# Causal mask of the SSD decay block moved into the PSUM accumulation, with the score and B-transpose evacuations merged and small buffer and ordering edits

A Trainium2 kernel in raw Bass, reviewed for correctness before it was run.

## The reference

~~~python
import numpy as np
import jax
import jax.numpy as jnp
def _softmax(x, axis=-1):
    return jax.nn.softmax(x, axis=axis)
def _gelu(x):
    return jax.nn.gelu(x, approximate=True)
def _silu(x):
    return jax.nn.silu(x)
def _sigmoid(x):
    return jax.nn.sigmoid(x)
def _layernorm(x, axis=-1, eps=1e-05):
    m = jnp.mean(x, axis=axis, keepdims=True)
    v = jnp.var(x, axis=axis, keepdims=True)
    return (x - m) / jnp.sqrt(v + eps)
def _scatter_add(tgt, idx, src, axis=0):
    return tgt.at[idx].add(src)
def _segment_sum(src, seg, n):
    return jax.ops.segment_sum(src, seg, n)
kernel_name = 'mk_adaln_d1_jaxref_r4_6833bc'
def setup_inputs(seed: int=0):
    np.random.seed(seed)
    _w = jnp.asarray
    def _L0_attn_setup():
        import jax, jax.numpy as jnp
        import numpy as np
        D_MODEL = 256
        D_STATE = 128
        D_CONV = 4
        HEADDIM = 64
        EXPAND = 2
        NGROUPS = 1
        CHUNK = 64
        D_INNER = EXPAND * D_MODEL
        NHEADS = D_INNER // HEADDIM
        CONV_DIM = D_INNER + 2 * NGROUPS * D_STATE
        D_IN_PROJ = 2 * D_INNER + 2 * NGROUPS * D_STATE + NHEADS
        EPS = 1e-05
        def _causal_dwconv(x, w, b):
            xp = jnp.pad(x, ((0, 0), (D_CONV - 1, 0), (0, 0))).transpose(0, 2, 1)
            y = jax.lax.conv_general_dilated(xp, w[:, None, :], window_strides=(1,), padding='VALID', dimension_numbers=('NCH', 'OIH', 'NCH'), feature_group_count=w.shape[0])
            return y.transpose(0, 2, 1) + b
        def _ssd(x, dt, A, Bm, Cm):
            b, l, h, p = x.shape
            g, n = (Bm.shape[2], Bm.shape[3])
            nc = l // CHUNK
            xc = x.reshape(b, nc, CHUNK, h, p)
            dtc = dt.reshape(b, nc, CHUNK, h)
            Bc = jnp.repeat(Bm.reshape(b, nc, CHUNK, g, n), h // g, axis=3)
            Cc = jnp.repeat(Cm.reshape(b, nc, CHUNK, g, n), h // g, axis=3)
            dA = dtc * A
            dA_cs = jnp.cumsum(dA, axis=2)
            xt = xc * dtc[..., None]
            diff = dA_cs[:, :, :, None, :] - dA_cs[:, :, None, :, :]
            causal = jnp.tril(jnp.ones((CHUNK, CHUNK), bool))[None, None, :, :, None]
            Lmat = jnp.where(causal, jnp.exp(diff), 0.0)
            scores = jnp.einsum('bcihn,bcjhn->bcijh', Cc, Bc) * Lmat
            y_diag = jnp.einsum('bcijh,bcjhp->bcihp', scores, xt)
            decay_states = jnp.exp(dA_cs[:, :, -1:, :] - dA_cs)
            states = jnp.einsum('bcjhn,bcjh,bcjhp->bchpn', Bc, decay_states, xt)
            chunk_decay = jnp.exp(dA_cs[:, :, -1, :])
            def step(s_prev, inp):
                cd, st = inp
                return (cd[:, :, None, None] * s_prev + st, s_prev)
            init = jnp.zeros((b, h, p, n), x.dtype)
            _, prev_states = jax.lax.scan(step, init, (jnp.moveaxis(chunk_decay, 1, 0), jnp.moveaxis(states, 1, 0)))
            prev_states = jnp.moveaxis(prev_states, 0, 1)
            y_off = jnp.einsum('bcihn,bcih,bchpn->bcihp', Cc, jnp.exp(dA_cs), prev_states)
            return (y_diag + y_off).reshape(b, l, h, p)
        key = jax.random.key(seed)
        ks = jax.random.split(key, 9)
        B, L = (1, 1024)
        hidden_states = jax.random.normal(ks[0], (B, L, D_MODEL), jnp.float32)
        W_in = jax.random.normal(ks[1], (D_MODEL, D_IN_PROJ), jnp.float32) * D_MODEL ** (-0.5)
        conv_w = jax.random.normal(ks[2], (CONV_DIM, D_CONV), jnp.float32) * D_CONV ** (-0.5)
        conv_b = jnp.zeros((CONV_DIM,), jnp.float32)
        dt = jnp.exp(jax.random.uniform(ks[3], (NHEADS,), jnp.float32) * (np.log(0.1) - np.log(0.001)) + np.log(0.001))
        dt_bias = dt + jnp.log(-jnp.expm1(-dt))
        A_log = jnp.log(jax.random.uniform(ks[4], (NHEADS,), jnp.float32) * 15.0 + 1.0)
        D = jax.random.normal(ks[5], (NHEADS,), jnp.float32)
        norm_w = jnp.ones((D_INNER,), jnp.float32)
        W_out = jax.random.normal(ks[6], (D_INNER, D_MODEL), jnp.float32) * D_INNER ** (-0.5)
        return {'hidden_states': hidden_states, 'W_in': W_in, 'conv_w': conv_w, 'conv_b': conv_b, 'dt_bias': dt_bias, 'A_log': A_log, 'D': D, 'norm_w': norm_w, 'W_out': W_out}
    _L0_attn_in = _L0_attn_setup()
    def _L0_ffn_setup():
        import jax, jax.numpy as jnp
        import numpy as np
        THRESHOLD = 0.1
        key = jax.random.key(seed)
        k1, k2, k3 = jax.random.split(key, 3)
        B, S, D, E = (4, 1024, 256, 8)
        inputs = jax.random.normal(k1, (B, S, D), dtype=jnp.float32)
        gate_w = jax.random.normal(k2, (D, E), dtype=jnp.float32) * 0.02
        gate_b = jnp.zeros((E,), dtype=jnp.float32)
        expert_w = jax.random.normal(k3, (E, D, D), dtype=jnp.float32) * 0.02
        expert_b = jnp.zeros((E, D), dtype=jnp.float32)
        return {'inputs': inputs, 'gate_w': gate_w, 'gate_b': gate_b, 'expert_w': expert_w, 'expert_b': expert_b}
    _L0_ffn_in = _L0_ffn_setup()
    _L0_c = _w((lambda *s: np.random.randn(*s).astype(np.float32) * 0.05)(8, 256))
    _L0_wmod = _w((lambda *s: np.random.randn(*s).astype(np.float32) * 0.05)(256, 6 * 256) * 256 ** (-0.5))
    _d = {'L0_attn_hidden_states': _L0_attn_in['hidden_states'], 'L0_attn_W_in': _L0_attn_in['W_in'], 'L0_attn_conv_w': _L0_attn_in['conv_w'], 'L0_attn_conv_b': _L0_attn_in['conv_b'], 'L0_attn_dt_bias': _L0_attn_in['dt_bias'], 'L0_attn_A_log': _L0_attn_in['A_log'], 'L0_attn_D': _L0_attn_in['D'], 'L0_attn_norm_w': _L0_attn_in['norm_w'], 'L0_attn_W_out': _L0_attn_in['W_out'], 'L0_ffn_gate_w': _L0_ffn_in['gate_w'], 'L0_ffn_gate_b': _L0_ffn_in['gate_b'], 'L0_ffn_expert_w': _L0_ffn_in['expert_w'], 'L0_ffn_expert_b': _L0_ffn_in['expert_b'], 'L0_c': _L0_c, 'L0_wmod': _L0_wmod}
    _x0 = _d['L0_attn_hidden_states']
    _d['L0_attn_hidden_states'] = jax.random.normal(jax.random.fold_in(jax.random.key(seed), 1), (8, 2048, 256), dtype=_x0.dtype)
    del _x0
    return _d
def reference(L0_attn_hidden_states, L0_attn_W_in, L0_attn_conv_w, L0_attn_conv_b, L0_attn_dt_bias, L0_attn_A_log, L0_attn_D, L0_attn_norm_w, L0_attn_W_out, L0_ffn_gate_w, L0_ffn_gate_b, L0_ffn_expert_w, L0_ffn_expert_b, L0_c, L0_wmod):
    def _L0_attn_ref(hidden_states, W_in, conv_w, conv_b, dt_bias, A_log, D, norm_w, W_out):
        import jax, jax.numpy as jnp
        import numpy as np
        D_MODEL = 256
        D_STATE = 128
        D_CONV = 4
        HEADDIM = 64
        EXPAND = 2
        NGROUPS = 1
        CHUNK = 64
        D_INNER = EXPAND * D_MODEL
        NHEADS = D_INNER // HEADDIM
        CONV_DIM = D_INNER + 2 * NGROUPS * D_STATE
        D_IN_PROJ = 2 * D_INNER + 2 * NGROUPS * D_STATE + NHEADS
        EPS = 1e-05
        def _causal_dwconv(x, w, b):
            xp = jnp.pad(x, ((0, 0), (D_CONV - 1, 0), (0, 0))).transpose(0, 2, 1)
            y = jax.lax.conv_general_dilated(xp, w[:, None, :], window_strides=(1,), padding='VALID', dimension_numbers=('NCH', 'OIH', 'NCH'), feature_group_count=w.shape[0])
            return y.transpose(0, 2, 1) + b
        def _ssd(x, dt, A, Bm, Cm):
            b, l, h, p = x.shape
            g, n = (Bm.shape[2], Bm.shape[3])
            nc = l // CHUNK
            xc = x.reshape(b, nc, CHUNK, h, p)
            dtc = dt.reshape(b, nc, CHUNK, h)
            Bc = jnp.repeat(Bm.reshape(b, nc, CHUNK, g, n), h // g, axis=3)
            Cc = jnp.repeat(Cm.reshape(b, nc, CHUNK, g, n), h // g, axis=3)
            dA = dtc * A
            dA_cs = jnp.cumsum(dA, axis=2)
            xt = xc * dtc[..., None]
            diff = dA_cs[:, :, :, None, :] - dA_cs[:, :, None, :, :]
            causal = jnp.tril(jnp.ones((CHUNK, CHUNK), bool))[None, None, :, :, None]
            Lmat = jnp.where(causal, jnp.exp(diff), 0.0)
            scores = jnp.einsum('bcihn,bcjhn->bcijh', Cc, Bc) * Lmat
            y_diag = jnp.einsum('bcijh,bcjhp->bcihp', scores, xt)
            decay_states = jnp.exp(dA_cs[:, :, -1:, :] - dA_cs)
            states = jnp.einsum('bcjhn,bcjh,bcjhp->bchpn', Bc, decay_states, xt)
            chunk_decay = jnp.exp(dA_cs[:, :, -1, :])
            def step(s_prev, inp):
                cd, st = inp
                return (cd[:, :, None, None] * s_prev + st, s_prev)
            init = jnp.zeros((b, h, p, n), x.dtype)
            _, prev_states = jax.lax.scan(step, init, (jnp.moveaxis(chunk_decay, 1, 0), jnp.moveaxis(states, 1, 0)))
            prev_states = jnp.moveaxis(prev_states, 0, 1)
            y_off = jnp.einsum('bcihn,bcih,bchpn->bcihp', Cc, jnp.exp(dA_cs), prev_states)
            return (y_diag + y_off).reshape(b, l, h, p)
        b, l, _ = hidden_states.shape
        zxbcdt = hidden_states @ W_in
        z = zxbcdt[..., :D_INNER]
        xBC = zxbcdt[..., D_INNER:D_INNER + CONV_DIM]
        dt = zxbcdt[..., D_INNER + CONV_DIM:]
        xBC = jax.nn.silu(_causal_dwconv(xBC, conv_w, conv_b))
        x = xBC[..., :D_INNER].reshape(b, l, NHEADS, HEADDIM)
        Bm = xBC[..., D_INNER:D_INNER + NGROUPS * D_STATE].reshape(b, l, NGROUPS, D_STATE)
        Cm = xBC[..., D_INNER + NGROUPS * D_STATE:].reshape(b, l, NGROUPS, D_STATE)
        dt = jax.nn.softplus(dt + dt_bias)
        A = -jnp.exp(A_log)
        y = _ssd(x, dt, A, Bm, Cm) + x * D[None, None, :, None]
        y = y.reshape(b, l, D_INNER)
        y = y * jax.nn.silu(z)
        y = y * jax.lax.rsqrt(jnp.mean(y * y, axis=-1, keepdims=True) + EPS) * norm_w
        return y @ W_out
    def _L0_ffn_ref(inputs, gate_w, gate_b, expert_w, expert_b):
        import jax, jax.numpy as jnp
        import numpy as np
        THRESHOLD = 0.1
        d = inputs.shape[-1]
        x = inputs.reshape(-1, d)
        gate_logits = jax.nn.softmax(x @ gate_w + gate_b, axis=-1)
        selected = (gate_logits >= THRESHOLD).astype(x.dtype)
        weights = gate_logits * selected
        wsum = jnp.sum(weights, axis=-1, keepdims=True)
        weights = weights / jnp.where(wsum == 0, jnp.ones_like(wsum), wsum)
        E = expert_w.shape[0]
        out = jnp.zeros((x.shape[0], expert_w.shape[-1]), dtype=x.dtype)
        for e in range(E):
            out = out + weights[:, e:e + 1] * (x @ expert_w[e] + expert_b[e])
        return out.reshape(*inputs.shape[:-1], out.shape[-1])
    x = L0_attn_hidden_states
    mod = (_silu(L0_c) @ L0_wmod).reshape(L0_c.shape[0], 6, 1, -1)
    sa, ca, ga, sb, cb, gb = (mod[:, 0], mod[:, 1], mod[:, 2], mod[:, 3], mod[:, 4], mod[:, 5])
    ga = (2 * (ga >= 0) - 1) * jnp.maximum(jnp.abs(ga), 0.25)
    gb = (2 * (gb >= 0) - 1) * jnp.maximum(jnp.abs(gb), 0.25)
    h = _layernorm(x, axis=-1) * (1 + ca) + sa
    x = x + ga * _L0_attn_ref(h, L0_attn_W_in, L0_attn_conv_w, L0_attn_conv_b, L0_attn_dt_bias, L0_attn_A_log, L0_attn_D, L0_attn_norm_w, L0_attn_W_out)
    h = _layernorm(x, axis=-1) * (1 + cb) + sb
    x = x + gb * _L0_ffn_ref(h, L0_ffn_gate_w, L0_ffn_gate_b, L0_ffn_expert_w, L0_ffn_expert_b)
    return x
_drawn_inputs = setup_inputs
def setup_inputs(seed=0):
    import zlib
    import numpy as np
    out = dict(_drawn_inputs(seed))
    spreads = {'L0_attn_conv_b': (0.0, 0.1),
     'L0_attn_norm_w': (1.0, 0.2),
     'L0_ffn_gate_b': (0.0, 0.755),
     'L0_ffn_expert_b': (0.0, 0.735)}
    factors = {'L0_ffn_gate_w': 2.794}
    for name, (base, spread) in spreads.items():
        noise = np.random.default_rng([zlib.crc32(name.encode()), seed]).standard_normal(out[name].shape)
        drawn = base * np.exp(spread * noise) if base else spread * noise
        out[name] = jnp.asarray(drawn.astype(out[name].dtype))
    for name, factor in factors.items():
        out[name] = (out[name] * factor).astype(out[name].dtype)
    return out
~~~

## The kernel before

This version produced NaN or inf:

~~~text
NonfiniteError: dt.float32@pd1_set+256:[[512, 128], [1, 128]]_acted has 1481 nonfinite elements, 9.039306640625%
~~~

Parts that the change does not touch are left out, as marked.

~~~python
from contextlib import ExitStack
import numpy as np
import concourse.bass as bass
from concourse import mybir
ALU = mybir.AluOpType
ACT = mybir.ActivationFunctionType
AX = mybir.AxisListType
F32 = mybir.dt.float32
F32R = mybir.dt.float32r
BF16 = mybir.dt.bfloat16
P = 128
class Stage:
    def __init__(self, sem, runs, steps):
        self.sem = sem
        self.runs = runs
        self.n = len(steps)
        self.at = {name: i + 1 for i, name in enumerate(steps)}
        assert len(self.at) == self.n
        self.said = 0
    def done(self, name, instruction):
        assert self.at[name] == self.said % self.n + 1, (name, self.said)
        self.said += 1
# ... lines 23 to 26 left out
def adaln_mamba_moe(nc, x_in, w_in, conv_w, conv_b, dt_bias, a_log, d_skip, norm_w, w_out,
                    gate_w, gate_b, exp_w, exp_b, c_in, w_mod, out):
    NB, L, DM = x_in.shape
    DI = w_out.shape[0]
    NH = a_log.shape[0]
    HD = DI // NH
    CD = conv_w.shape[0]
    TAPS = conv_w.shape[1]
    NS = (CD - DI) // 2
    NE = gate_w.shape[1]
    KT = DM // P
    FT = CD // P
    XT = DI // P
    T = 4
    GT = T * P
    NG = NB * L // GT
    NTILE = NG * T
    GPB = L // GT
    H = TAPS - 1
    EPS = 1e-5
    THRESHOLD = 0.1
    BIG = 3e38
    assert NS == P and DI == 512 and DM == 256 and GPB == 4 and NG % 2 == 0 and FT == 6
    ZH = DI // 2
    ZD = ZH + NH
    CX = DI + NH
    WC = CX + CD
    EC = NE + NE * DM
    x_tok = x_in.rearrange("b l d -> (b l) d")
    out_tok = out.rearrange("b l d -> (b l) d")
    with ExitStack() as ctx:
        def sb(name, shape, dt=F32):
            return ctx.enter_context(nc.sbuf_tensor(name, shape, dt))
        def bank(name):
            return ctx.enter_context(nc.psum_tensor(name, [P, 512], F32))
        def sem(name):
            return ctx.enter_context(nc.semaphore(name))
        pa = [bank("pa0"), bank("pa1")]
        pd = [bank("pd0"), bank("pd1")]
        px = bank("px")
        py = bank("py")
        pe_ = [bank("pe0"), bank("pe1")]
        ident = sb("ident", [P, P])
        identb = sb("identb", [P, P], BF16)
        tri = sb("tri", [P, P])
        sel = sb("sel", [3 * NH, NH, P], BF16)
        neghalf = sb("neghalf", [P, T])
        eps = sb("eps", [P, T])
        w_hi = sb("w_hi", [P, KT, WC], F32R)
        w_lo = sb("w_lo", [P, KT, WC], F32R)
        e_hi = sb("e_hi", [P, KT, EC], F32R)
        e_lo = sb("e_lo", [P, KT, EC], F32R)
        wo = sb("wo", [P, XT, DM])
        eb = sb("eb", [NE, DM])
        gb_rep = sb("gb_rep", [P, NE])
        cw = sb("cw", [P, FT, TAPS])
        cb = sb("cb", [P, FT])
        nw = sb("nw", [P, XT])
        a_rep = sb("a_rep", [P, NH])
        dtb_rep = sb("dtb_rep", [P, NH])
        d_rep = sb("d_rep", [P, NH])
        cT = sb("cT", [P, KT, NB])
        thc = sb("thc", [P, KT, NB])
        hc = sb("hc", [P, KT, NB])
        scT = sb("scT", [P, KT, NB])
        expa = sb("expa", [P, NH])
        modT = sb("modT", [P, NB, 4, KT])
        par1 = sb("par1", [P, 2, KT])
        par2 = sb("par2", [P, 2, KT])
        gates = sb("gates", [P, NB, 2, DM])
        xin = sb("xin", [P, T, DM])
        xres = sb("xres", [P, T, DM])
# ... lines 99 to 105 left out
        raw = sb("raw", [P, 2, H + GT])
        hist = sb("hist", [P, 2, FT, H])
        acc = sb("acc", [P, 2, GT])
        th = sb("th", [P, 2, GT])
# ... lines 110 to 117 left out
        sp1 = sb("sp1", [P, T, NH])
        dt = sb("dt", [P, 2, T, NH])
        dA = sb("dA", [P, T, NH])
        e3in = sb("e3in", [P, 3, T, NH])
        e3 = sb("e3", [P, 2, 3, T, NH])
        ncs = sb("ncs", [P, 2, T, NH])
        r1 = sb("r1", [P, T, NH])
        parts = sb("parts", [P, T, 3, NH], BF16)
        csT = sb("csT", [3 * NH, 2, T, P], BF16)
        gs = sb("gs", [P, P])
        bt = sb("bt", [P, P])
        xt = sb("xt", [P, DI])
        xdt = sb("xdt", [P, DI])
        xs = sb("xs", [P, DI])
        lm = sb("lm", [P, NH, P])
        mm = sb("mm", [P, NH, P])
        gsgn, gabs = lm[0:NB, 0:NH // 2].rearrange("p a n -> p (a n)"), lm[0:NB, NH // 2:].rearrange("p a n -> p (a n)")
        grow = mm[0:NB, 0:NH // 2].rearrange("p a n -> p (a n)")
        zero_or_s = sb("zero_or_s", [P, 2, DI])
        s_even = sb("s_even", [P, DI])
        sres = sb("sres", [P, DI])
        y4 = sb("y4", [P, 2, DI])
        ysq = sb("ysq", [P, DI], BF16)
        ssq = sb("ssq", [P, 2])
# ... lines 142 to 160 left out
        wgT = sb("wgT", [NE, P])
        eacc = sb("eacc", [P, 2, DM])
        ex = sb("ex", [P, 4, DM])
        outb = sb("outb", [P, 2, DM])
        s_ld = sem("s_ld")
        s_xin = [sem(f"s_xin{t}") for t in range(T)]
        s_xres = [sem(f"s_xres{t}") for t in range(T)]
        s_out = [sem("s_out0"), sem("s_out1")]
        POOL0 = Stage(sem("pool_0"), 1, ["z_ident", "ident", "identb", "o_tri", "tri",
                                         "z_sel", "sel0", "sel1", "sel2", "neghalf", "eps", "szero", "hist"])
        ACT0 = Stage(sem("act_0"), 1, ["thc", "expa"] + [f"g{b}" for b in range(NB)])
        PE0 = Stage(sem("pe_0"), 1, ["grow", "mod"] + [f"g{b}" for b in range(NB)])
        DVE0 = Stage(sem("dve_0"), 1,
                     ["hc", "scT", "sgn", "abs", "max", "grow"] + [f"m{j}{k}" for j in range(4) for k in range(KT)]
                     + ["cw", "cb", "a_rep"] + [f"w{i}{x}" for i in range(4) for x in ("hi", "lo")]
                     + [f"wo{k}" for k in range(XT)] + ["ghi", "ehi", "glo", "elo"])
        PEN = Stage(sem("pe_n"), NTILE, ["hT"])
        ACTN = Stage(sem("act_n"), NTILE, ["h0", "h1"])
        DVEN = Stage(sem("dve_n"), NTILE, ["st", "par", "mv", "xn", "hi"])
        POOLN = Stage(sem("pool_n"), NTILE, ["ve", "rstd", "lo"])
        PEA = Stage(sem("pe_a"), NG, ["z0", "z1", "ft5", "z2", "z3", "ft4", "cs", "ft0", "ft1", "csT", "ft2", "ft3"])
        ACTA = Stage(sem("act_a"), NG,
                     ["tz0a", "tz0b", "tz1a", "tz1b", "raw5", "acc5", "th5"]
                     + ["tz2a", "tz2b", "tz3a", "tz3b", "u", "ln", "raw4", "acc4", "th4"]
                     + ["raw0", "acc0", "e3", "raw1", "acc1", "csT", "th0", "th1"]
                     + ["raw2", "acc2", "raw3", "acc3", "th2", "th3"])
        def conv_steps(f):
            return [f"halo{f}", f"tap{f}a", f"tap{f}b", f"tap{f}c", f"hist{f}"]
        DVEA = Stage(sem("dve_a"), NG,
                     ["gz0a", "gz0b", "dtb0", "gz1a", "gz1b", "dtb1"] + conv_steps(5) + ["silu5"]
                     + ["gz2a", "gz2b", "dtb2", "gz3a", "gz3b", "dtb3", "nabs", "w1", "nc1", "sp1", "dt", "dA"]
                     + conv_steps(4) + ["silu4"]
                     + ["cs", "dcs", "ncs", "p0", "r1", "p1", "p2"]
                     + conv_steps(0) + ["silu0"] + conv_steps(1) + ["silu1"]
                     + conv_steps(2) + ["silu2"] + conv_steps(3) + ["silu3"])
        PEB = Stage(sem("pe_b"), NTILE, ["D", "G", "xT", "yoff", "ydiag", "state"])
        ACTB = Stage(sem("act_b"), NTILE, ["bt"] + [f"L{h}" for h in range(4)] + ["xt"] + [f"L{h}" for h in range(4, NH)] + ["sq"])
        DVEB = Stage(sem("dve_b"), NTILE, ["gs", "M", "y1", "y3", "y4", "S"])
        DVES = Stage(sem("dve_s"), NG // 2, ["sres"])
        POOLB = Stage(sem("pool_b"), NTILE, ["xdt", "xs", "scd", "xd", "y2"])
        PEC = Stage(sem("pe_c1"), NTILE, ["yT", "wout", "h2T"])
        ACTC = Stage(sem("act_c1"), NTILE, ["yT", "h0", "h1"])
        DVEC = Stage(sem("dve_c1"), NTILE, ["o1", "st", "par", "mv", "xn", "hi"])
        POOLC = Stage(sem("pool_c1"), NTILE, ["ms", "rs", "x2", "ve", "rstd", "lo"])
        PEE = Stage(sem("pe_e"), NTILE, ["e0", "e1", "e2", "wT", "e3", "e4"])
        ACTE = Stage(sem("act_e"), NTILE, ["exp", "ex3", "ex4", "wT", "ex5", "ex6"])
        DVEE = Stage(sem("dve_e"), NTILE, ["lg", "max", "rsum", "rp", "pr", "wsel", "rw", "rz", "rr", "wg",
                                           "acc0", "acc1", "acc2", "acc7", "bias"])
        POOLE = Stage(sem("pool_e"), NTILE, ["a34", "a56", "a3456", "all", "og", "out"])
# ... lines 210 to 214 left out
        stage_g = xres[:, 0, 0:KT * NE].rearrange("p (k n) -> p k n", k=KT)
        all_ones = tri[:, P - 1:P].to_broadcast([P, P])
        def rep(ap, n, w):
            return ap[:, None, :].to_broadcast([P, n, w])
        def spread(ap, n, w):
# ... lines 220 to 276 left out
        BANK = {"ft5": 0, "ft4": 0, "cs": 0, "ft0": 1, "ft1": 0, "csT": 1, "ft2": 0, "ft3": 1}
        HT_BANK = [1, 1, 1, 0]
        FTS = [5, 4, 0, 1, 2, 3]
        def turn(f):
            return FTS.index(f) % 2
        def two_back(eng, stage, step, f, g):
            i = FTS.index(f)
            stage.after(eng, f"{step}{FTS[(i - 2) % FT]}", g if i >= 2 else g - 1)
        POOL_ORDER = [("rs", 1), ("a56", 3), ("all", 3), ("n_rstd", -8), ("xdt", 0), ("xs", 0), ("scd", 0), ("og", 3),
                      ("out", 3), ("x2", 1), ("xd", 0), ("rstd", 1), ("y2", 0), ("a34", 2), ("lo", 1), ("n_lo", -8)]
        PE_ORDER = [("D", 0), ("G", 0), ("xT", 0), ("yT", 1), "a", ("e0", 2), ("wout", 1), ("yoff", 0), "a", ("e1", 2),
                    ("ydiag", 0), ("e2", 2), ("state", 0), "a*", ("h2T", 1), ("hT", -8), ("e3", 2), ("e4", 2)]
        ACT_ORDER = [("bt", 0), ("L03", 0), ("xt", 0), ("yT", 1), ("L47", 0), "a", ("exp", 2), "a", "a", ("ex34", 2), "a",
                     ("h2", 1), ("n_h", -8), ("wT", 2), "a*", ("sq", 0), ("ex56", 2)]
        DVE_ORDER = [("n_st", -8), ("sres", 0), ("gs", 0), "a", ("soft1", 2), ("M", 0), ("soft2", 2), "a", ("soft3", 2), ("o1", 1),
                     ("y1", 0), "a", ("st", 1), "a", ("mv", 1), ("acc12", 2), ("n_xn", -8), "a", ("xn", 1), ("y3", 0),
                     ("y4", 0), ("S", 0), ("hi", 1), ("n_hi", -8), "a*", ("acc7", 2), ("bias", 2)]
        block = ctx.enter_context(nc.Block())
        loads = []
        def load(dst, src):
            loads.append((dst, src))
        wv = w_in.rearrange("(k p) n -> p k n", p=P)
        for k in range(KT):
            load(cT[:, k], c_in[:, k * P:(k + 1) * P].rearrange("b p -> p b"))
        for dst, src in ((gb_rep, gate_b), (a_rep, a_log), (dtb_rep, dt_bias), (d_rep, d_skip)):
            load(dst[:], src.rearrange("(o n) -> o n", o=1).to_broadcast([P, src.shape[0]]))
# ... lines 303 to 314 left out
        LOADED = 16 * len(loads)
        @block.sync
        def _(sp):
# ... lines 318 to 338 left out
            for o in s_out:
                sp.wait_ge(o, 16 * NTILE // 2)
        @block.gpsimd
        def _(pool):
            D0 = POOL0.done
            def own(name):
                POOL0.after(pool, name, 0)
            D0("z_ident", pool.memset(ident[:], 0.0))
            own("z_ident")
            D0("ident", pool.affine_select(out=ident[:], in_=ident[:], compare_op=ALU.not_equal, fill=1.0,
                                           base=0, pattern=[[-1, P]], channel_multiplier=1))
            own("ident")
            D0("identb", pool.tensor_copy(identb[:], ident[:]))
            D0("o_tri", pool.memset(tri[:], 1.0))
            own("o_tri")
            D0("tri", pool.affine_select(out=tri[:], in_=tri[:], compare_op=ALU.is_ge, fill=0.0,
                                         base=0, pattern=[[1, P]], channel_multiplier=-1))
            D0("z_sel", pool.memset(sel[:], 0.0))
            own("z_sel")
            for part in range(3):
                D0(f"sel{part}", pool.affine_select(out=sel[:], in_=sel[:], compare_op=ALU.not_equal, fill=1.0,
                                                    base=-part * NH, pattern=[[-1, NH], [0, P]], channel_multiplier=1))
                own(f"sel{part}")
            D0("neghalf", pool.memset(neghalf[:], -0.5))
            D0("eps", pool.memset(eps[:], EPS))
            D0("szero", pool.memset(zero_or_s[:], 0.0))
            D0("hist", pool.memset(hist[:], 0.0))
            own("eps")
            def n_rstd(pool, x):
                DVEN.after(pool, "mv", x.n)
                POOLN.after(pool, "rstd", x.n - 1)
                POOLN.done("ve", pool.tensor_tensor(ve1[:], mv1[:, 1:2], eps[:, 0:1], ALU.add))
                POOLN.after(pool, "ve", x.n)
                DVEN.after(pool, "xn", x.n - 1)
                POOLN.done("rstd", pool.tensor_tensor(rstd1[:], ve1[:], neghalf[:, 0:1], ALU.pow))
            def n_lo(pool, x):
                DVEN.after(pool, "hi", x.n)
# ... lines 376 to 431 left out
            def e_all(pool, x):
                DVEE.after(pool, "bias", x.n)
                POOLE.after(pool, "a3456", x.n)
                POOLE.done("all", pool.tensor_tensor(ex[:, 0], ex[:, 0], eacc[:, 0], ALU.add))
            def e_og(pool, x):
                if isinstance(x.n, int):
                    POOLE.after(pool, "all", x.n)
                POOLE.done("og", pool.tensor_tensor(ex[:, 0], ex[:, 0], gate_of(x.batch, 1), ALU.mult))
            def e_out(pool, x):
                POOLE.after(pool, "og", x.n)
                if not isinstance(x.n, int) or x.n >= 2:
                    pool.wait_ge(s_out[x.t % 2], 8 * (x.n - x.t % 2))
                POOLE.done("out", pool.tensor_tensor(outb[:, x.t % 2], ex[:, 0], x2[:, x.t % 2], ALU.add))
            run(pool, POOL_ORDER,
                {"n_rstd": n_rstd, "n_lo": n_lo, "xdt": xdt_, "xs": xs_, "xd": xd_, "scd": scd_, "y2": y2_, "rs": c_rs,
                 "x2": c_x2, "rstd": c_rstd, "lo": c_lo, "a34": e_34, "a56": e_56, "all": e_all, "og": e_og, "out": e_out}, [[]] * T)
        @block.scalar
        def _(act):
            act.wait_ge(s_ld, LOADED)
            ACT0.done("thc", act.activation(thc[:], cT[:], ACT.Tanh, scale=0.5))
            ACT0.done("expa", act.activation(expa[:], a_rep[:], ACT.Exp))
            for b in range(NB):
                PE0.after(act, f"g{b}", 0)
                ACT0.done(f"g{b}", act.activation(gates[:, b].rearrange("p a n -> p (a n)"), pe_[b % 2][:], ACT.Copy))
            def n_h(act, x):
                PEN.after(act, "hT", x.n)
                DVEN.after(act, "hi", x.n - 2)
                POOLN.after(act, "lo", x.n - 2)
                for k in range(KT):
                    ACTN.done(f"h{k}", act.activation(hf[:, x.t % 2, k], pa[HT_BANK[x.t]][:, k * P:(k + 1) * P], ACT.Identity,
                                                      bias=par1[:, 0, k:k + 1], scale=par1[:, 1, k:k + 1]))
            def z(i):
                def piece(act, x):
                    PEA.after(act, f"z{i}", x.g)
                    if i == 0:
                        DVEB.after(act, "y4", T * (x.g - 2) + T - 1)
                    for half in range(2):
                        ACTA.done(f"tz{i}{'ab'[half]}", act.activation(
# ... lines 470 to 481 left out
            def tanh(f):
                def piece(act, x):
                    DVEA.after(act, f"tap{f}c", x.g)
                    ACTA.done(f"th{f}", act.activation(th[:, turn(f)], acc[:, turn(f)], ACT.Tanh))
                return piece
            def exp_u(act, x):
# ... lines 488 to 493 left out
                ACTA.done("ln", act.activation(lnw[:], w1[:], ACT.Ln))
            def decays(act, x):
                DVEA.after(act, "dcs", x.g)
                ACTA.done("e3", act.activation(e3[:, x.q], e3in[:], ACT.Exp))
            def cs_rows(act, x):
                PEA.after(act, "csT", x.g)
                ACTA.done("csT", act.activation(csT[:, x.q].rearrange("p t n -> p (t n)"), pa1_bf[0:3 * NH, 0:GT], ACT.Copy))
            def bt_(act, x):
                PEB.after(act, "G", x.n)
                DVEB.after(act, "gs", x.n)
                PEB.after(act, "state", x.n - 1)
                ACTB.done("bt", act.activation(bt[:], py[:, P:2 * P], ACT.Copy))
            def decay(h0, h1):
                def step(act, x):
                    PEB.after(act, "D", x.n)
                    DVEB.after(act, "M", x.n - 1)
                    for h in range(h0, h1):
                        ACTB.done(f"L{h}", act.activation(lm[:, h], pd[h // 4][:, h % 4 * P:(h % 4 + 1) * P], ACT.Exp,
                                                          bias=ncs[:, x.q, x.t, h:h + 1]))
                return step
            def xt_(act, x):
                PEB.after(act, "xT", x.n)
                POOLB.after(act, "y2", x.n - 1)
                ACTB.done("xt", act.activation(xt[:], px[:], ACT.Copy))
            def sq_(act, x):
                DVEB.after(act, "y4", x.n)
                POOLC.after(act, "ms", x.n - 2)
                ACTB.done("sq", act.activation(ysq[:], y4[:, x.t % 2], ACT.Square, scale=DI ** -0.5,
                                               accum_out=ssq[:, x.t % 2:x.t % 2 + 1]))
            def yT_(act, x):
# ... lines 524 to 546 left out
            def wT_(act, x):
                PEE.after(act, "wT", x.n)
                PEE.after(act, "e4", x.n - 1)
                ACTE.done("wT", act.activation(wgT[:], pe_[0][0:NE, 0:P], ACT.Copy))
            run(act, ACT_ORDER,
                {"n_h": n_h, "bt": bt_, "L03": decay(0, 4), "L47": decay(4, NH), "xt": xt_, "sq": sq_, "yT": yT_, "h2": h2,
                 "exp": exp_, "ex34": expert_pair(3, 0, "e2"), "ex56": expert_pair(5, 1, "e3"), "wT": wT_},
                [[z(0), z(1), raws(5), tanh(5)],
# ... lines 555 to 557 left out
        @block.vector
        def _(dve):
            D0 = DVE0.done
            def own(name):
                DVE0.after(dve, name, 0)
            dve.wait_ge(s_ld, LOADED)
            D0("hc", dve.tensor_scalar(hc[:], cT[:], 0.5, None, ALU.mult))
            own("hc")
            ACT0.after(dve, "thc", 0)
            D0("scT", dve.scalar_tensor_tensor(out=scT[:], in0=thc[:], scalar=1.0, in1=hc[:], op0=ALU.add, op1=ALU.mult))
            PE0.after(dve, "grow", 0)
            D0("sgn", dve.tensor_scalar(gsgn, pe_[0][0:NB, :], 0.0, 2.0, ALU.is_ge, ALU.mult))
            D0("abs", dve.tensor_scalar(gabs, pe_[0][0:NB, :], -1.0, None, ALU.mult))
            own("abs")
            D0("max", dve.scalar_tensor_tensor(out=gabs, in0=gabs, scalar=0.25, in1=pe_[0][0:NB, :], op0=ALU.max, op1=ALU.max))
            own("max")
            D0("grow", dve.scalar_tensor_tensor(out=grow, in0=gsgn, scalar=-1.0, in1=gabs, op0=ALU.add, op1=ALU.mult))
            PE0.after(dve, "mod", 0)
            for j in range(4):
                for k in range(KT):
                    c0 = (j * KT + k) * NB
                    D0(f"m{j}{k}", dve.tensor_scalar(modT[:, :, j, k], pd[0][:, c0:c0 + NB], float(j % 2), None, ALU.add))
            D0("cw", dve.tensor_scalar(cw[:], cw[:], 0.5, None, ALU.mult))
            D0("cb", dve.tensor_scalar(cb[:], cb[:], 0.5, None, ALU.mult))
            ACT0.after(dve, "expa", 0)
            D0("a_rep", dve.tensor_scalar(a_rep[:], expa[:], -1.0, None, ALU.mult))
            for i, (a, b, f) in enumerate(((0, ZH, 0.5), (ZH, ZD, 1.0), (ZD, CX, 0.5), (CX, WC, 1.0))):
                D0(f"w{i}hi", dve.tensor_scalar(w_hi[:, :, a:b], stage_w[:, :, a:b], f, None, ALU.mult))
# ... lines 586 to 597 left out
            ACT0.after(dve, f"g{NB - 1}", 0)
            def n_st(dve, x):
                dve.wait_ge(s_xin[x.t], 16 * (x.g + 1))
                DVEN.done("st", dve.bn_stats(st1[:], xin[:, x.t]))
# ... lines 602 to 605 left out
                DVEN.done("mv", dve.bn_aggr(mv1[:], st1[:]))
            def n_xn(dve, x):
                POOLN.after(dve, "rstd", x.n)
                DVEN.done("xn", dve.tensor_scalar(xin[:, x.t], xin[:, x.t], mv1[:, 0:1], rstd1[:], ALU.subtract, ALU.mult))
            def n_hi(dve, x):
                ACTN.after(dve, "h1", x.n)
                PEA.after(dve, "ft3", x.g - 2)
# ... lines 613 to 622 left out
            def conv(f):
                def tap(j):
                    def piece(dve, x):
                        A = DVEA.done
# ... lines 627 to 665 left out
            def cs_(dve, x):
# ... lines 667 to 672 left out
                DVEA.done("ncs", dve.tensor_scalar(ncs[:, x.q], e3in[:, 0], -1.0, None, ALU.mult))
                PEA.after(dve, "csT", x.g - 1)
                DVEA.done("p0", dve.tensor_copy(parts[:, :, 0], e3in[:, 0]))
            def parts_(dve, x):
# ... lines 677 to 680 left out
                DVEA.after(dve, "p1", x.g)
                DVEA.done("p2", dve.tensor_tensor(parts[:, :, 2], r1[:], parts[:, :, 1], ALU.subtract))
            def sres_(dve, x):
                if x.q == 0 and x.t == 0:
                    DVEB.after(dve, "S", x.n - 1)
                    PEB.after(dve, "yoff", x.n - 2 * T)
                    POOLB.after(dve, "scd", x.n - 2 * T)
                    DVES.done("sres", dve.tensor_copy(sres[:].rearrange("p (a n) -> p a n", a=1),
                                                      zero_or_s[:, bass.ds(x.p % (GPB // 2), 1)]))
            def gs_(dve, x):
                PEB.after(dve, "G", x.n)
                DVEB.after(dve, "M", x.n - 1)
                DVEB.done("gs", dve.tensor_tensor(gs[:], py[:, 0:P], tri[:], ALU.mult))
            def M_(dve, x):
                ACTB.after(dve, f"L{NH - 1}", x.n)
                PEB.after(dve, "ydiag", x.n - 1)
                DVEB.after(dve, "gs", x.n)
                DVEB.done("M", dve.scalar_tensor_tensor(out=mm[:], in0=lm[:], scalar=BIG, in1=rep(gs[:], NH, P),
                                                        op0=ALU.min, op1=ALU.mult))
            def y1_(dve, x):
                PEB.after(dve, "yoff", x.n)
                ACTA.after(dve, "e3", x.g)
                PEC.after(dve, "yT", x.n - 2)
                ACTB.after(dve, "sq", x.n - 2)
                DVEB.done("y1", dve.tensor_tensor(y4[:, x.t % 2], px[:], spread(e3[:, x.q, 0, x.t], NH, HD), ALU.mult))
            def y3_(dve, x):
                PEB.after(dve, "ydiag", x.n)
                POOLB.after(dve, "y2", x.n)
                DVEB.done("y3", dve.tensor_tensor(y4[:, x.t % 2], py[:], y4[:, x.t % 2], ALU.add))
            def y4_(dve, x):
                DVEB.after(dve, "y3", x.n)
                DVEA.after(dve, "gz3b", x.g)
                DVEB.done("y4", dve.tensor_tensor(y4[:, x.t % 2], y4[:, x.t % 2], gz[:, x.q, x.t], ALU.mult))
            def S_(dve, x):
                PEB.after(dve, "state", x.n)
                POOLB.after(dve, "scd", x.n)
                DVEB.done("S", dve.tensor_tensor(state_of(x), state_of(x), px[:], ALU.add))
# ... lines 718 to 740 left out
            E = DVEE.done
            def soft1(dve, x):
                PEE.after(dve, "e0", x.n)
                ACTE.after(dve, "exp", x.n - 1)
                E("lg", dve.tensor_tensor(lg[:], pe_[1][:, 0:NE], gb_rep[:], ALU.add))
                DVEE.after(dve, "lg", x.n)
                E("max", dve.tensor_reduce(nmax[:], lg[:], AX.X, ALU.max, negate=True))
            def chain(*ops):
                def step(dve, x):
                    before = None
                    for name, op in ops:
                        if before:
                            DVEE.after(dve, before, x.n)
                        E(name, op(dve, x))
                        before = name
                return step
            def rsum(dve, x):
                ACTE.after(dve, "exp", x.n)
                return dve.tensor_reduce(sums_[:, 0:1], pexp[:], AX.X, ALU.add)
            def acc0(dve, x):
                return dve.tensor_scalar(eacc[:, 0], pe_[1][:, NE:NE + DM], wg[:, 0:1], None, ALU.mult)
            def wg_(dve, x):
                PEE.after(dve, "wT", x.n - 1)
                ACTE.after(dve, "ex6", x.n - 1)
                return dve.tensor_scalar(wg[:], wsel[:], sums_[:, 3:4], None, ALU.mult)
            soft2 = chain(
                ("rsum", rsum),
                ("rp", lambda dve, x: dve.reciprocal(sums_[:, 1:2], sums_[:, 0:1])),
                ("pr", lambda dve, x: dve.tensor_scalar(pr[:], pexp[:], sums_[:, 1:2], None, ALU.mult)),
                ("wsel", lambda dve, x: dve.scalar_tensor_tensor(out=wsel[:], in0=pr[:], scalar=THRESHOLD, in1=pr[:],
                                                                 op0=ALU.is_ge, op1=ALU.mult)))
            soft3 = chain(
                ("rw", lambda dve, x: dve.tensor_reduce(sums_[:, 2:3], wsel[:], AX.X, ALU.add)),
                ("rz", lambda dve, x: dve.scalar_tensor_tensor(out=sums_[:, 2:3], in0=sums_[:, 2:3], scalar=0.0,
                                                               in1=sums_[:, 2:3], op0=ALU.is_equal, op1=ALU.add)),
                ("rr", lambda dve, x: dve.reciprocal(sums_[:, 3:4], sums_[:, 2:3])),
                ("wg", wg_),
                ("acc0", acc0))
            def soft3_(dve, x):
                DVEE.after(dve, "wsel", x.n)
                soft3(dve, x)
            def add_expert(e, src, before):
                def step(dve, x):
                    PEE.after(dve, "e1" if e < 3 else "e4", x.n)
                    DVEE.after(dve, before, x.n)
                    return dve.scalar_tensor_tensor(out=eacc[:, e % 2], in0=src, scalar=wg[:, e:e + 1],
                                                    in1=eacc[:, (e + 1) % 2], op0=ALU.mult, op1=ALU.add)
                return step
            def acc12(dve, x):
                E("acc1", add_expert(1, pe_[1][:, 0:DM], "acc0")(dve, x))
                E("acc2", add_expert(2, pe_[1][:, DM:2 * DM], "acc1")(dve, x))
            def acc7(dve, x):
                E("acc7", add_expert(7, pe_[0][:, 0:DM], "acc2")(dve, x))
            def bias_(dve, x):
                DVEE.after(dve, "acc7", x.n)
                POOLE.after(dve, "all", x.n - 1)
                E("bias", dve.tensor_tensor(eacc[:, 0], pe_[0][:, DM:2 * DM], eacc[:, 1], ALU.add))
            run(dve, DVE_ORDER,
                {"n_st": n_st, "n_xn": n_xn, "n_hi": n_hi, "sres": sres_, "gs": gs_, "M": M_, "y1": y1_, "y3": y3_, "y4": y4_,
                 "S": S_, "o1": o1_, "st": st_, "mv": mv_, "xn": xn_, "hi": hi_, "soft1": soft1, "soft2": soft2,
                 "soft3": soft3_, "acc12": acc12, "acc7": acc7, "bias": bias_},
                [[z(0), z(1)] + conv(5) + [silu(5)],
                 [z(2), z(3), nabs_, w1_, dt_] + conv(4) + [silu(4)],
                 [cs_, parts_] + conv(0) + [silu(0)] + conv(1) + [silu(1)],
                 conv(2) + [silu(2)] + conv(3) + [silu(3)]])
        @block.tensor
        def _(pe):
            def mm_(o, l, r, start, stop):
                return pe.matmul(o, lhsT=l, rhs=r, start=start, stop=stop, skip_group_check=True)
            def split(o, ahi, alo, bhi, blo, cols):
                for k in range(KT):
                    for i, (l, r) in enumerate(((ahi(k), bhi), (ahi(k), blo), (alo(k), bhi))):
                        last = mm_(o, l, r[:, k, cols], k == 0 and i == 0, k == KT - 1 and i == 2)
                return last
            pe.wait_ge(s_ld, LOADED)
            POOL0.after(pe, "hist", 0)
            DVE0.after(pe, "scT", 0)
            for j, m in enumerate((2, 5)):
# ... lines 819 to 859 left out
            def ft(f, free):
                def piece(pe, x):
                    free(x)
                    cols = slice(CX + f * P, CX + (f + 1) * P)
                    for k in range(KT):
                        for i, (l, r) in enumerate(((w_hi, h_hi), (w_hi, h_lo), (w_lo, h_hi))):
                            last = mm_(pa[BANK[f"ft{f}"]][:], l[:, k, cols], r[:, x.q, k], k == 0 and i == 0, k == KT - 1 and i == 2)
                    PEA.done(f"ft{f}", last)
                return piece
            def cs(pe, x):
                ACTA.after(pe, "acc4", x.g)
                DVEA.after(pe, "dA", x.g)
                flat = dA[:].rearrange("p t h -> p (t h)")
                mm_(pa[0][:, 0:T * NH], tri[:], flat, True, True)
                PEA.done("cs", mm_(pa[0][:, T * NH:2 * T * NH], all_ones, flat, True, True))
            def csT_(pe, x):
                ACTA.after(pe, "acc0", x.g)
                DVEA.after(pe, "p2", x.g)
                for t in range(T):
                    last = pe.transpose(pa1_bf[0:3 * NH, t * P:(t + 1) * P], parts[:, t].rearrange("p a h -> p (a h)"), identb[:])
                PEA.done("csT", last)
            def D_(pe, x):
                ACTA.after(pe, "csT", x.g)
                ACTB.after(pe, f"L{NH - 1}", x.n - 1)
                for h in range(NH):
                    last = mm_(pd[h // 4][:, h % 4 * P:(h % 4 + 1) * P], sel[:, h], csT[:, x.q, x.t], True, True)
                PEB.done("D", last)
            def G_(pe, x):
                DVEA.after(pe, "silu5", x.g)
                DVEA.after(pe, "silu4", x.g)
                DVEB.after(pe, "y3", x.n - 1)
                mm_(py[:, 0:P], feat[:, x.q, XT, x.tok], feat[:, x.q, XT + 1, x.tok], True, True)
                PEB.done("G", pe.transpose(py[:, P:2 * P], feat[:, x.q, XT, x.tok], ident[:]))
            def xT_(pe, x):
                DVEA.after(pe, "silu3", x.g)
                DVEB.after(pe, "S", x.n - 1)
                for f in range(XT):
                    last = pe.transpose(px[:, f * P:(f + 1) * P], feat[:, x.q, f, x.tok], ident[:])
                PEB.done("xT", last)
            def yoff_(pe, x):
                ACTB.after(pe, "xt", x.n)
                state_ready(pe, x)
                PEB.done("yoff", mm_(px[:], feat[:, x.q, XT + 1, x.tok], state_before(x), True, True))
            def ydiag_(pe, x):
                DVEB.after(pe, "M", x.n)
                POOLB.after(pe, "xdt", x.n)
                ACTB.after(pe, "bt", x.n)
                for h in range(NH):
                    last = mm_(py[:, h * HD:(h + 1) * HD], mm[:, h], xdt[:, h * HD:(h + 1) * HD], True, True)
                PEB.done("ydiag", last)
            def state_(pe, x):
                POOLB.after(pe, "xs", x.n)
                DVEB.after(pe, "y1", x.n)
                PEB.done("state", mm_(px[:], bt[:], xs[:], True, True))
            def yT_(pe, x):
                DVEB.after(pe, "y4", x.n)
                DVEE.after(pe, "bias", x.n - 2)
                for f in range(XT):
                    last = pe.transpose(pe_[0][:, f * P:(f + 1) * P], y4[:, x.t % 2, f * P:(f + 1) * P], ident[:])
                PEC.done("yT", last)
            def wout_(pe, x):
                ACTC.after(pe, "yT", x.n)
                for k in range(XT):
                    last = mm_(pe_[0][:, 0:DM], yT[:, k], wo[:, k], k == 0, k == XT - 1)
                PEC.done("wout", last)
            def h2T_(pe, x):
                DVEC.after(pe, "xn", x.n)
                DVEE.after(pe, "acc2", x.n - 1)
                for k in range(KT):
                    last = pe.transpose(pe_[1][:, k * P:(k + 1) * P], xn2[:, k * P:(k + 1) * P], ident[:])
                PEC.done("h2T", last)
            def experts(i, free):
                def step(pe, x):
# ... lines 933 to 967 left out
_INS = ['L0_attn_hidden_states', 'L0_attn_W_in', 'L0_attn_conv_w', 'L0_attn_conv_b', 'L0_attn_dt_bias', 'L0_attn_A_log',
        'L0_attn_D', 'L0_attn_norm_w', 'L0_attn_W_out', 'L0_ffn_gate_w', 'L0_ffn_gate_b', 'L0_ffn_expert_w',
        'L0_ffn_expert_b', 'L0_c', 'L0_wmod']
def kernel(**inputs):
# ... lines 972 to 977 left out
    for name in _INS:
        a = _np.ascontiguousarray(inputs[name])
        arrays[f"in_{name}_dram"] = a
        args.append(nc.dram_tensor(f"in_{name}_dram", a.shape, _mybir.dt.from_np(a.dtype), kind="ExternalInput").ap())
    shape = inputs['L0_attn_hidden_states'].shape
    args.append(nc.dram_tensor("out_0_dram", shape, _mybir.dt.float32, kind="ExternalOutput").ap())
# ... lines 984 to 987 left out
~~~

## The change

The change stops the decay exponential from overflowing above the causal boundary. A bf16 mask of 0 and -1e30 is written into each `pd` bank by an identity matmul, and the per-head cumulative sums are accumulated on top, so `Exp` gives 0 in the masked half. The triangular multiply and the clamp on VectorE are then unnecessary, so ScalarE copies the scores and the transposed B together into `gbt`, and `M` becomes a plain product. `thc` is folded into `scT` to save SBUF, and the wait that protects `eacc[:, 0]` moves to its first writer, `acc0`.

~~~diff
--- before.py
+++ after.py
@@ -44,9 +44,9 @@
     GPB = L // GT
     H = TAPS - 1
     EPS = 1e-5
     THRESHOLD = 0.1
-    BIG = 3e38
+    BIG = -1e30
     assert NS == P and DI == 512 and DM == 256 and GPB == 4 and NG % 2 == 0 and FT == 6
     ZH = DI // 2
     ZD = ZH + NH
     CX = DI + NH
@@ -69,8 +69,9 @@
         ident = sb("ident", [P, P])
         identb = sb("identb", [P, P], BF16)
         tri = sb("tri", [P, P])
         sel = sb("sel", [3 * NH, NH, P], BF16)
+        negmask = sb("negmask", [P, P], BF16)
         neghalf = sb("neghalf", [P, T])
         eps = sb("eps", [P, T])
         w_hi = sb("w_hi", [P, KT, WC], F32R)
         w_lo = sb("w_lo", [P, KT, WC], F32R)
@@ -85,9 +86,8 @@
         a_rep = sb("a_rep", [P, NH])
         dtb_rep = sb("dtb_rep", [P, NH])
         d_rep = sb("d_rep", [P, NH])
         cT = sb("cT", [P, KT, NB])
-        thc = sb("thc", [P, KT, NB])
         hc = sb("hc", [P, KT, NB])
         scT = sb("scT", [P, KT, NB])
         expa = sb("expa", [P, NH])
         modT = sb("modT", [P, NB, 4, KT])
@@ -123,10 +123,9 @@
         ncs = sb("ncs", [P, 2, T, NH])
         r1 = sb("r1", [P, T, NH])
         parts = sb("parts", [P, T, 3, NH], BF16)
         csT = sb("csT", [3 * NH, 2, T, P], BF16)
-        gs = sb("gs", [P, P])
-        bt = sb("bt", [P, P])
+        gbt = sb("gbt", [P, 2, P])
         xt = sb("xt", [P, DI])
         xdt = sb("xdt", [P, DI])
         xs = sb("xs", [P, DI])
         lm = sb("lm", [P, NH, P])
@@ -166,9 +165,9 @@
         s_xin = [sem(f"s_xin{t}") for t in range(T)]
         s_xres = [sem(f"s_xres{t}") for t in range(T)]
         s_out = [sem("s_out0"), sem("s_out1")]
         POOL0 = Stage(sem("pool_0"), 1, ["z_ident", "ident", "identb", "o_tri", "tri",
-                                         "z_sel", "sel0", "sel1", "sel2", "neghalf", "eps", "szero", "hist"])
+                                         "z_neg", "negmask", "z_sel", "sel0", "sel1", "sel2", "neghalf", "eps", "szero", "hist"])
         ACT0 = Stage(sem("act_0"), 1, ["thc", "expa"] + [f"g{b}" for b in range(NB)])
         PE0 = Stage(sem("pe_0"), 1, ["grow", "mod"] + [f"g{b}" for b in range(NB)])
         DVE0 = Stage(sem("dve_0"), 1,
                      ["hc", "scT", "sgn", "abs", "max", "grow"] + [f"m{j}{k}" for j in range(4) for k in range(KT)]
@@ -194,9 +193,9 @@
                      + conv_steps(0) + ["silu0"] + conv_steps(1) + ["silu1"]
                      + conv_steps(2) + ["silu2"] + conv_steps(3) + ["silu3"])
         PEB = Stage(sem("pe_b"), NTILE, ["D", "G", "xT", "yoff", "ydiag", "state"])
         ACTB = Stage(sem("act_b"), NTILE, ["bt"] + [f"L{h}" for h in range(4)] + ["xt"] + [f"L{h}" for h in range(4, NH)] + ["sq"])
-        DVEB = Stage(sem("dve_b"), NTILE, ["gs", "M", "y1", "y3", "y4", "S"])
+        DVEB = Stage(sem("dve_b"), NTILE, ["M", "y1", "y3", "y4", "S"])
         DVES = Stage(sem("dve_s"), NG // 2, ["sres"])
         POOLB = Stage(sem("pool_b"), NTILE, ["xdt", "xs", "scd", "xd", "y2"])
         PEC = Stage(sem("pe_c1"), NTILE, ["yT", "wout", "h2T"])
         ACTC = Stage(sem("act_c1"), NTILE, ["yT", "h0", "h1"])
@@ -287,9 +286,9 @@
         PE_ORDER = [("D", 0), ("G", 0), ("xT", 0), ("yT", 1), "a", ("e0", 2), ("wout", 1), ("yoff", 0), "a", ("e1", 2),
                     ("ydiag", 0), ("e2", 2), ("state", 0), "a*", ("h2T", 1), ("hT", -8), ("e3", 2), ("e4", 2)]
         ACT_ORDER = [("bt", 0), ("L03", 0), ("xt", 0), ("yT", 1), ("L47", 0), "a", ("exp", 2), "a", "a", ("ex34", 2), "a",
                      ("h2", 1), ("n_h", -8), ("wT", 2), "a*", ("sq", 0), ("ex56", 2)]
-        DVE_ORDER = [("n_st", -8), ("sres", 0), ("gs", 0), "a", ("soft1", 2), ("M", 0), ("soft2", 2), "a", ("soft3", 2), ("o1", 1),
+        DVE_ORDER = [("n_st", -8), ("sres", 0), "a", ("soft1", 2), ("M", 0), ("soft2", 2), "a", ("soft3", 2), ("o1", 1),
                      ("y1", 0), "a", ("st", 1), "a", ("mv", 1), ("acc12", 2), ("n_xn", -8), "a", ("xn", 1), ("y3", 0),
                      ("y4", 0), ("S", 0), ("hi", 1), ("n_hi", -8), "a*", ("acc7", 2), ("bias", 2)]
         block = ctx.enter_context(nc.Block())
         loads = []
@@ -352,8 +351,12 @@
             D0("o_tri", pool.memset(tri[:], 1.0))
             own("o_tri")
             D0("tri", pool.affine_select(out=tri[:], in_=tri[:], compare_op=ALU.is_ge, fill=0.0,
                                          base=0, pattern=[[1, P]], channel_multiplier=-1))
+            D0("z_neg", pool.memset(negmask[:], 0.0))
+            own("z_neg")
+            D0("negmask", pool.affine_select(out=negmask[:], in_=negmask[:], compare_op=ALU.is_ge, fill=BIG,
+                                             base=0, pattern=[[1, P]], channel_multiplier=-1))
             D0("z_sel", pool.memset(sel[:], 0.0))
             own("z_sel")
             for part in range(3):
                 D0(f"sel{part}", pool.affine_select(out=sel[:], in_=sel[:], compare_op=ALU.not_equal, fill=1.0,
@@ -447,9 +450,9 @@
                  "x2": c_x2, "rstd": c_rstd, "lo": c_lo, "a34": e_34, "a56": e_56, "all": e_all, "og": e_og, "out": e_out}, [[]] * T)
         @block.scalar
         def _(act):
             act.wait_ge(s_ld, LOADED)
-            ACT0.done("thc", act.activation(thc[:], cT[:], ACT.Tanh, scale=0.5))
+            ACT0.done("thc", act.activation(scT[:], cT[:], ACT.Tanh, scale=0.5))
             ACT0.done("expa", act.activation(expa[:], a_rep[:], ACT.Exp))
             for b in range(NB):
                 PE0.after(act, f"g{b}", 0)
                 ACT0.done(f"g{b}", act.activation(gates[:, b].rearrange("p a n -> p (a n)"), pe_[b % 2][:], ACT.Copy))
@@ -499,11 +502,11 @@
                 PEA.after(act, "csT", x.g)
                 ACTA.done("csT", act.activation(csT[:, x.q].rearrange("p t n -> p (t n)"), pa1_bf[0:3 * NH, 0:GT], ACT.Copy))
             def bt_(act, x):
                 PEB.after(act, "G", x.n)
-                DVEB.after(act, "gs", x.n)
                 PEB.after(act, "state", x.n - 1)
-                ACTB.done("bt", act.activation(bt[:], py[:, P:2 * P], ACT.Copy))
+                DVEB.after(act, "M", x.n - 1)
+                ACTB.done("bt", act.activation(gbt[:].rearrange("p a n -> p (a n)"), py[:, 0:2 * P], ACT.Copy))
             def decay(h0, h1):
                 def step(act, x):
                     PEB.after(act, "D", x.n)
                     DVEB.after(act, "M", x.n - 1)
@@ -563,9 +566,9 @@
             dve.wait_ge(s_ld, LOADED)
             D0("hc", dve.tensor_scalar(hc[:], cT[:], 0.5, None, ALU.mult))
             own("hc")
             ACT0.after(dve, "thc", 0)
-            D0("scT", dve.scalar_tensor_tensor(out=scT[:], in0=thc[:], scalar=1.0, in1=hc[:], op0=ALU.add, op1=ALU.mult))
+            D0("scT", dve.scalar_tensor_tensor(out=scT[:], in0=scT[:], scalar=1.0, in1=hc[:], op0=ALU.add, op1=ALU.mult))
             PE0.after(dve, "grow", 0)
             D0("sgn", dve.tensor_scalar(gsgn, pe_[0][0:NB, :], 0.0, 2.0, ALU.is_ge, ALU.mult))
             D0("abs", dve.tensor_scalar(gabs, pe_[0][0:NB, :], -1.0, None, ALU.mult))
             own("abs")
@@ -686,18 +689,13 @@
                     PEB.after(dve, "yoff", x.n - 2 * T)
                     POOLB.after(dve, "scd", x.n - 2 * T)
                     DVES.done("sres", dve.tensor_copy(sres[:].rearrange("p (a n) -> p a n", a=1),
                                                       zero_or_s[:, bass.ds(x.p % (GPB // 2), 1)]))
-            def gs_(dve, x):
-                PEB.after(dve, "G", x.n)
-                DVEB.after(dve, "M", x.n - 1)
-                DVEB.done("gs", dve.tensor_tensor(gs[:], py[:, 0:P], tri[:], ALU.mult))
             def M_(dve, x):
                 ACTB.after(dve, f"L{NH - 1}", x.n)
                 PEB.after(dve, "ydiag", x.n - 1)
-                DVEB.after(dve, "gs", x.n)
-                DVEB.done("M", dve.scalar_tensor_tensor(out=mm[:], in0=lm[:], scalar=BIG, in1=rep(gs[:], NH, P),
-                                                        op0=ALU.min, op1=ALU.mult))
+                ACTB.after(dve, "bt", x.n)
+                DVEB.done("M", dve.tensor_tensor(mm[:], lm[:], rep(gbt[:, 0], NH, P), ALU.mult))
             def y1_(dve, x):
                 PEB.after(dve, "yoff", x.n)
                 ACTA.after(dve, "e3", x.g)
                 PEC.after(dve, "yT", x.n - 2)
@@ -757,8 +755,9 @@
             def rsum(dve, x):
                 ACTE.after(dve, "exp", x.n)
                 return dve.tensor_reduce(sums_[:, 0:1], pexp[:], AX.X, ALU.add)
             def acc0(dve, x):
+                POOLE.after(dve, "all", x.n - 1)
                 return dve.tensor_scalar(eacc[:, 0], pe_[1][:, NE:NE + DM], wg[:, 0:1], None, ALU.mult)
             def wg_(dve, x):
                 PEE.after(dve, "wT", x.n - 1)
                 ACTE.after(dve, "ex6", x.n - 1)
@@ -792,12 +791,11 @@
             def acc7(dve, x):
                 E("acc7", add_expert(7, pe_[0][:, 0:DM], "acc2")(dve, x))
             def bias_(dve, x):
                 DVEE.after(dve, "acc7", x.n)
-                POOLE.after(dve, "all", x.n - 1)
                 E("bias", dve.tensor_tensor(eacc[:, 0], pe_[0][:, DM:2 * DM], eacc[:, 1], ALU.add))
             run(dve, DVE_ORDER,
-                {"n_st": n_st, "n_xn": n_xn, "n_hi": n_hi, "sres": sres_, "gs": gs_, "M": M_, "y1": y1_, "y3": y3_, "y4": y4_,
+                {"n_st": n_st, "n_xn": n_xn, "n_hi": n_hi, "sres": sres_, "M": M_, "y1": y1_, "y3": y3_, "y4": y4_,
                  "S": S_, "o1": o1_, "st": st_, "mv": mv_, "xn": xn_, "hi": hi_, "soft1": soft1, "soft2": soft2,
                  "soft3": soft3_, "acc12": acc12, "acc7": acc7, "bias": bias_},
                 [[z(0), z(1)] + conv(5) + [silu(5)],
                  [z(2), z(3), nabs_, w1_, dt_] + conv(4) + [silu(4)],
@@ -880,10 +878,12 @@
                 PEA.done("csT", last)
             def D_(pe, x):
                 ACTA.after(pe, "csT", x.g)
                 ACTB.after(pe, f"L{NH - 1}", x.n - 1)
-                for h in range(NH):
-                    last = mm_(pd[h // 4][:, h % 4 * P:(h % 4 + 1) * P], sel[:, h], csT[:, x.q, x.t], True, True)
+                for b in range(2):
+                    mm_(pd[b][:], identb[:], rep(negmask[:], 4, P), True, False)
+                    for h in range(4):
+                        last = mm_(pd[b][:, h * P:(h + 1) * P], sel[:, 4 * b + h], csT[:, x.q, x.t], False, h == 3)
                 PEB.done("D", last)
             def G_(pe, x):
                 DVEA.after(pe, "silu5", x.g)
                 DVEA.after(pe, "silu4", x.g)
@@ -909,9 +909,9 @@
                 PEB.done("ydiag", last)
             def state_(pe, x):
                 POOLB.after(pe, "xs", x.n)
                 DVEB.after(pe, "y1", x.n)
-                PEB.done("state", mm_(px[:], bt[:], xs[:], True, True))
+                PEB.done("state", mm_(px[:], gbt[:, 1], xs[:], True, True))
             def yT_(pe, x):
                 DVEB.after(pe, "y4", x.n)
                 DVEE.after(pe, "bias", x.n - 2)
                 for f in range(XT):
~~~

## The check

The check is the build for the chip, then a run in the instruction-level simulator with its race detector on. The run must end, and the outputs must be finite and agree with the reference within bounds. The ways it can end:

A. it passes
B. a data race: two accesses to the same memory (SBUF, PSUM or DRAM) that nothing orders, a PSUM bank conflict among them
C. a semaphore race: a wait that different increments can meet, or an increment or clear that is not ordered with a wait and can change what the wait sees
D. deadlock or hang: instructions wait on each other for ever, whether the build finds the cycle, the simulator stops, or the run times out
E. NaN or inf turns up in an output or on the way
F. wrong values: finite, but they differ from the reference by more than the check allows
G. a read of memory that was never written or still holds another tile's data, or an access out of bounds
H. the build refuses the kernel: no space, an operand or instruction that the hardware rules do not allow, or a check of the builder such as low-precision accumulation
I. the chip stops the program with an error

## The review, before the run

**Mask orientation.** `D` gives `out[i, j] = cs_j`, and `bias=ncs` subtracts `cs_i`, so the partition is the source token and the column is the target token. Causality keeps j >= i. `negmask` uses `pattern=[[1, P]], channel_multiplier=-1` with `is_ge`, the same predicate as `tri`, so it holds 0 for j >= p and -1e30 elsewhere. `identb` transposed times that is the mask itself.

**Numerics.** In the masked half, -1e30 plus a sum of at most some thousands stays finite, and its exponential is 0. In the kept half `cs_j - cs_i` is at most about 0, so `lm` is at most about 1. G is finite and 0 times G is 0, so dropping `tri` and the clamp is sound. bf16 holds -1e30, and kept entries add an exact 0 to the three bf16 parts.

**PSUM bits.** The first matmul of each bank covers all 512 columns and 128 partitions with `start=True`. It clears and then sets every bit that the four later matmuls need. Those use `start=False` on disjoint 128-column ranges, so each adds once. This matches the accumulation rule on the Trainium skill's PSUM page. Only the last matmul carries stop, but `skip_group_check=True` is set and stop has no effect on the data. `D` still waits for `L{NH-1}` of n-1, the last reader of both banks.

**`negmask` setup.** The list has `z_neg`, `negmask` between `tri` and `z_sel`, and the calls run in that order, so the assertion in `done` holds. `own("z_neg")` orders the memset before the select. PE waits for `hist`, now step 15 and the last, which covers `negmask` and `identb`.

**`gbt`.**
- Its one writer is `bt_`. It waits for `G` n, `state` n-1 (reader of half 1) and `M` n-1 (reader of half 0).
- `M_` waits for `bt` n.
- `state_` has no direct wait on `bt`, but `ydiag_` waits for it earlier in the same PE stream.

**`py`.** ScalarE is now its only reader before `ydiag`, and `ydiag` waits for `bt` n. `G` n waits for `y3` n-1. The old DVE/ACT bank conflict that the `gs` wait guarded no longer exists.

**DVEB counts.** Five steps remain, all values come from `self.at`, and no visible wait names `gs`.

**`scT` in place.** ACT writes it, DVE waits for `thc` and overwrites it elementwise, and PE waits for the `scT` step.

**`eacc` and deadlock.** `acc0`(n) now waits for `all`(n-1).
- `acc0` runs in trip n+2 (offset 2), and `all`(n-1) also runs in trip n+2 (offset 3).
- In POOL that trip begins `rs`, `a56`, `all`. These need `bias`(n-1), which ends DVE trip n+1, and experts 5 and 6 of n-1, which end ACT trip n+1. `rs` needs `sq`, also from trip n+1.
- Nothing visible there needs DVE trip n+2, so no cycle forms.
- The move closes a real overwrite hazard, since `acc0` and `acc2` both write `eacc[:, 0]` before `bias`. The later `bias` write stays covered because DVE is in order.

**Early `M`.** `M`(i) needs `bt`(i) and `L7`(i). ACT needs `D`, `G`, `xT` and `yT` from PE trip i, which rest on DVE results of trip i-1. That is safe.

**Shapes and space.** The mask matmul pairs a `[P, 512]` output with a `[P, 4, P]` moving view whose middle step is 0. The element counts agree at 512, which is the limit. A builder demanding equal ranks would refuse it. SBUF grows by 256 B for `negmask` and shrinks by 64 B for `thc`, while `gs` plus `bt` equals `gbt`. The net is +192 B in a kernel that looks close to full.

**Least trusted place.** The least certain point is the build of `mm_(pd[b][:], identb[:], rep(negmask[:], 4, P), True, False)` together with the SBUF total. After it come the later stages, which the previous run may never have reached.

Chances: A 71%, B 6%, C 1%, D 3%, E 3%, F 6%, G 1%, H 8%, I 1%.

Forecast: A

## The result

The version passed the check.

## Why

The earlier failure names the place. `pd1_set+256:[[512, 128], [1, 128]]_acted` is an activation of columns 256 to 383 of `pd1`, which is head 6. The 1481 bad elements are 9.04% of 128 × 128.

`expa` is negated into `a_rep`, so the cumulative sums fall with the token index. `cs_j - cs_i` is then positive only for j < i, the half the reference discards. Infinities there came out of `Exp` itself. The old `min` with 3e38 ran later, in `M`, so it could not stop them from being produced.

**Mask before the exponential.** `mm_(pd[b][:], identb[:], rep(negmask[:], 4, P), True, False)` puts -1e30 in the discarded half and 0 elsewhere. The head matmuls add to it with `False` as start. The exponent is then hugely negative or at most about 0.
- With start on the head matmuls as well, each would overwrite the mask in its own columns. On `h == 0` alone it would clear the bits of the whole bank, and the other three heads would overwrite too, by the rule on the Trainium skill's PSUM page. Either way the old overflow returns.
- A fill of -inf would put 0 × -inf into the identity product and give NaN.
- `negmask` uses the predicate and pattern of `tri`, so the dropped triangular multiply is replaced exactly.

**Mask readiness.** PE waits for `hist`. The new steps are sixth and seventh of fifteen, so the wait covers them. Had they been listed and issued after `hist`, that wait would no longer cover them.

**`gbt`.** ScalarE overwrites both halves at once, so it must follow both readers.
- `PEB.after(act, "state", x.n - 1)` covers half 1, and `DVEB.after(act, "M", x.n - 1)` covers half 0. The second is also implied by the first, because `ydiag` waits for `M` and precedes `state` on PE.
- Both are also implied by `PEB.after(act, "G", x.n)`, since `G` of tile n comes after `state` of n-1 in the PE stream, so the two waits state the hazard rather than add an order.
- On the reading side, `M_` waits for `bt`, and `state_` follows `ydiag_`, which waits for `bt`.

**`py`.** The copy waits for `G`, `ydiag` waits for `bt`, and the next `G` waits for `y3`. VectorE no longer reads the bank before `ydiag`.

**`eacc[:, 0]`.** On DVE the first writer for tile n is `acc0`, in trip n+2. On POOL `all` for tile n-1 stands in trip n+2, after `rs` and `a56`. `acc0` waits for that `all`. In turn `all` waits for `bias` of n-1, the last entry of DVE trip n+1, so no cycle shows. In the old code the visible wait stood only at `bias`, after `acc0` and `acc2` had already written that slot. Whether the detector would have reported it is not run, since the earlier version stopped on nonfinite values.

**Tanh in `scT`.** ACT writes it, DVE waits for `thc`, and the in-place operation reads and writes the same elements.

The evidence does not separate the edits: no run has the mask alone. The margin to the value bounds, the SBUF total and the bodies left out above are not shown either. The pass shows that the 192 B added per partition fit and that the builder accepts the three-dimensional moving operand.

## On a chip

The masked half relies on `Exp` of about -1e30 giving zero: the skill page "ScalarE: Activation LUTs" reports zero for -Inf and says that inputs out of range are handled separately, but gives no result for this value. Nothing shown is a chip run, so that result, the timing and the real engine overlap stay open.

## The review in hindsight

The review was right, and the deciding step was the accumulation argument. It checked that the mask matmul sets the bits of all 512 columns before four non-start matmuls add on disjoint ranges, and that the mask shares the predicate of `tri`. It also counted trips for the moved `eacc` wait before calling it free of a cycle.

Two points are weak. It never used the printed failure: offset 256 in `pd1` with 1481 of 16384 elements would have tied the fault to head 6's exponential, and shown that the old clamp stood after the operation that overflowed. It also stated that `rs` needs `sq`, though the body of `c_rs` is left out above. The visible code supports only that `sq` waits for `ms`, so that link was assumed.

Its doubt about the operand's rank and the SBUF total was fair, since the code as printed does not settle it and the build did.

## What to carry to other kernels

A clamp after an exponential does not prevent the infinity, so mask the argument with a finite large negative number. When a mask is seeded in PSUM, let one matmul start the whole bank, let no later matmul in that bank start again until the last matmul that adds to it, and let none write the columns of the sums until they have been read. When two buffers merge into one copy, list the readers of both halves and make the single writer follow all of them. A wait that protects a slot belongs at the slot's first writer, and moving it calls for a fresh trip count for cycles.
